# A change to a kernel

A Trainium2 kernel in raw Bass. Each change is traced through the code before it is run; then its result is given, and at the end why.

## The inputs

From the reference program:

~~~python
kernel_name = 'mk_xattn_seq_d4_seqx_r4_b56f73'
~~~

The reference program's inputs, by name, type and shape:

~~~text
x: float32 [4, 512, 512]
ctx_2048: float32 [4, 1601, 512]
mask_BxS2_bf1: bool [4, 1601]
mask_Bx1xSxS2_ff0: float32 [4, 1, 512, 1601]
mask_BxS2_ik0: int32 [4, 1601]
L0_xattn_ln1_w: float32 [512]
L0_xattn_ln1_b: float32 [512]
L0_xattn_ln2_w: float32 [512]
L0_xattn_ln2_b: float32 [512]
L0_xattn_maa_x: float32 [512]
L0_xattn_maa_w1: float32 [512, 160]
L0_xattn_maa_w2: float32 [5, 32, 512]
L0_xattn_maa_stack: float32 [5, 512]
L0_xattn_time_decay: float32 [512]
L0_xattn_decay_w1: float32 [512, 64]
L0_xattn_decay_w2: float32 [64, 512]
L0_xattn_faaaa: float32 [32, 16]
L0_xattn_Wr: float32 [512, 512]
L0_xattn_Wk: float32 [512, 512]
L0_xattn_Wv: float32 [512, 512]
L0_xattn_Wg: float32 [512, 512]
L0_xattn_Wo: float32 [512, 512]
L0_xattn_gn_w: float32 [512]
L0_xattn_gn_b: float32 [512]
L0_xattn_ffn_maa_k: float32 [512]
L0_xattn_ffn_maa_r: float32 [512]
L0_xattn_ffn_Wk: float32 [512, 512]
L0_xattn_ffn_Wr: float32 [512, 512]
L0_xattn_ffn_Wv: float32 [512, 512]
L1_xattn_Wq: float32 [512, 512]
L1_xattn_Wk: float32 [512, 512]
L1_xattn_Wv: float32 [512, 512]
L1_xattn_Wo: float32 [512, 512]
L1_xattn_ln_gamma: float32 [512]
L1_xattn_ln_beta: float32 [512]
L1_xattn_gate: float32 [1]
L2_xattn_Wq: float32 [512, 512]
L2_xattn_bq: float32 [512]
L2_xattn_Wk: float32 [512, 128]
L2_xattn_bk: float32 [128]
L2_xattn_Wv: float32 [512, 128]
L2_xattn_bv: float32 [128]
L2_xattn_Wo: float32 [512, 512]
L2_xattn_bo: float32 [512]
L2_xattn_gamma: float32 [512]
L2_xattn_beta: float32 [512]
L3_xattn_q_w: float32 [512, 512]
L3_xattn_q_b: float32 [512]
L3_xattn_kv_w: float32 [512, 1024]
L3_xattn_kv_b: float32 [1024]
L3_xattn_out_w: float32 [512, 512]
L3_xattn_out_b: float32 [512]
L3_xattn_postnorm_w: float32 [512]
L3_xattn_mlp_w1: float32 [512, 2048]
L3_xattn_mlp_b1: float32 [2048]
L3_xattn_mlp_w2: float32 [2048, 512]
L3_xattn_mlp_b2: float32 [512]
~~~

## The kernel

This version passes the check below. Parts that the changes do not touch are left out, as marked.

~~~python
from contextlib import ExitStack
import concourse.bass as bass
from concourse import mybir
F32, F16 = mybir.dt.float32, mybir.dt.float16
U8, I32 = mybir.dt.uint8, mybir.dt.int32
ALU, ACT, AX = mybir.AluOpType, mybir.ActivationFunctionType, mybir.AxisListType
P = 128
B, T, E = 4, 512, 512
C = E // P
S2 = 1601
KT = 512
FULL, TAIL = S2 // KT, S2 % KT
HS = 16
MASKED = 32768.0
QUAD = 4
class Phase:
    def __init__(self, nc, ctx, tag):
        self.nc, self.ctx, self.tag, self.sems = nc, ctx, tag, []
    def sb(self, name, shape, dt=F32):
        return self.ctx.enter_context(self.nc.sbuf_tensor(f"{self.tag}_{name}", shape, dt))
    def ps(self, name, shape, dt=F32):
        return self.ctx.enter_context(self.nc.psum_tensor(f"{self.tag}_{name}", shape, dt))
# ... lines 23 to 34 left out
class Chain:
    def __init__(self, eng, sem):
        self.eng, self.sem, self.n = eng, sem, 0
    def __call__(self, ins):
        ins.then_inc(self.sem, 1)
# ... lines 40 to 51 stand in the diff
        ins.then_inc(self.product, 1)
        self.j += 1
class Drains:
    def __init__(self, nc, act, psum, product, drained):
        self.nc, self.act, self.psum, self.product, self.drained, self.j = nc, act, psum, product, drained, 0
    def __call__(self, out, func, m=P, n=T, **kw):
        self.act.wait_ge(self.product, self.j + 1)
        self.nc.scalar.activation(out, self.psum[0:m, self.j % 8, 0:n], func, **kw).then_inc(self.drained, 1)
        self.j += 1
def bc(ap, n):
    return ap.unsqueeze(1).broadcast_to([ap.shape[0], n, ap.shape[1]])
# ... lines 63 to 71 left out
    ph = Phase(nc, ctx, "const")
# ... lines 73 to 81 left out
def rwkv_inputs(nc, w, k):
    with ExitStack() as ctx:
        ph = Phase(nc, ctx, "mix")
        W = {n: Halves(ph.sb(n + "h", [P, C, E], F16), ph.sb(n + "l", [P, C, E], F16)) for n in ("Wk", "Wv", "Wr", "Wg")}
        w1 = ph.sb("w1", [P, C, 160])
# ... lines 87 to 114 left out
        psum = ph.ps("psum", [P, 8, T])
        small, product, drained, step = ph.sem("small"), ph.sem("product"), ph.sem("drained"), ph.sem("step")
        vrounded, vsplit, vstored = ph.sem("vrounded"), ph.sem("vsplit"), ph.sem("vstored")
        wloaded = {n: ph.sem(f"{n}_loaded") for n in ("w1", "w2", "dw", "Wk", "Wv", "Wr", "Wg")}
# ... lines 119 to 157 left out
        ends, total = {}, 0
        for b, what, part in order():
# ... lines 160 to 163 left out
        with nc.Block() as block:
            @block.sync
            def _(sp):
# ... lines 167 to 188 left out
                load_weight("w1", w1[:], chunked(w["maa_w1"]))
# ... lines 190 to 227 left out
            def _(pe):
                group = Banks(nc, pe, psum, product, drained)
                def mix_two(i, j):
                    for c in range(C):
# ... lines 232 to 234 left out
                        for n in (i, j):
                            r = slice(32 * n, 32 * n + 32)
                            nc.tensor.matmul(psum[:, group.j % 8, :], w2[r, f], th[r, :], start=True, stop=True,
# ... lines 238 to 240 left out
                def square_means():
                    if group.j >= 8:
                        pe.wait_ge(drained, group.j - 7)
                    for j in range(T // P):
                        ins = nc.tensor.matmul(psum[:, group.j % 8, j:j + 1], sq[:, 0, j * P:(j + 1) * P], k["mean"][:, 0:1],
# ... lines 246 to 248 left out
                def spread_rows():
                    if group.j >= 8:
                        pe.wait_ge(drained, group.j - 7)
                    for j in range(T // P):
                        ins = nc.tensor.matmul(psum[:, group.j % 8, j * P:(j + 1) * P], rowinv[:, j:j + 1].broadcast_to([P, P]),
# ... lines 254 to 256 left out
                for b, what, part in order():
# ... lines 258 to 266 left out
                    elif what == "lora":
                        if b == 0:
                            pe.wait_ge(wloaded["w1"], 16)
                        pe.wait_ge(shifted, b + 1)
                        group([(w1[:, c, 0:P], u[:, c, :]) for c in range(C)])
                        group([(w1[:, c, P:160], u[:, c, :]) for c in range(C)], m=32)
# ... lines 273 to 294 left out
                    else:
# ... lines 296 to 302 left out
                        for o in part:
                            group(split_pairs([(W[weight][:, c, o * P:(o + 1) * P], half[i][:, c, :]) for c in range(C)]))
            @block.scalar
            def _(act):
                drain = Drains(nc, act, psum, product, drained)
# ... lines 308 to 410 left out
            def _(dve):
# ... lines 412 to 440 left out
                def centre(b):
                    dve.wait_ge(drained, ends[b, "mean"])
                    nc.vector.tensor_tensor(x[b % 2][:], x[b % 2][:], bc(mean[:], C), ALU.subtract).then_inc(centred, 1)
# ... lines 444 to 517 left out
def norm_products(k, pe, group, x, squares, squared, n=T):
# ... lines 519 to 526 left out
def norm_steps(nc, dve, link, x, mean, centred_x, std, gamma, beta, out, drained, centred, mean_at, std_at, done, n=T):
    dve.wait_ge(drained, mean_at)
    nc.vector.tensor_tensor(centred_x[:, :, 0:n], x[:, :, 0:n], bc(mean[:, 0:n], C), ALU.subtract).then_inc(centred, 1)
# ... lines 530 to 536 left out
def split_store(sp, sem, w, name, b, rows, hi, lo, cols=slice(0, T)):
    n = cols.stop - cols.start if isinstance(cols, slice) else T
    for part, half in (("hi", hi), ("lo", lo)):
        dst = w[name + part].rearrange("(b c p) t -> b p c t", b=B, p=P)[b]
        sp.dma_start(dst[:, :, cols], half[:, :, 0:n]).then_inc(sem, 16)
def rwkv_outputs(nc, w, k):
    with ExitStack() as ctx:
        ph = Phase(nc, ctx, "ffn")
        WEIGHTS = ("Wo0", "ffn_Wk", "ffn_Wv", "ffn_Wr", "Wq1")
        split = lambda n, shape: Halves(ph.sb(n + "h", shape, F16), ph.sb(n + "l", shape, F16))
        W = {n: split(n, [P, C, E]) for n in WEIGHTS}
# ... lines 548 to 557 left out
        psum = ph.ps("psum", [P, 8, T])
        small, rows, product, drained, step = (ph.sem(n) for n in ("small", "rows", "product", "drained", "step"))
# ... lines 560 to 611 left out
        ends, count = {}, 0
        for b, what, part in order():
# ... lines 614 to 617 left out
        with nc.Block() as block:
# ... lines 619 to 667 left out
            def _(pe):
                group = Banks(nc, pe, psum, product, drained)
# ... lines 670 to 743 left out
            def _(act):
                drain = Drains(nc, act, psum, product, drained)
# ... lines 746 to 933 left out
            def _(dve):
# ... lines 935 to 968 left out
                def centre(b):
                    dve.wait_ge(drained, ends[b, "mean"])
                    nc.vector.tensor_tensor(o[:], x[b % 2][:], bc(mean[:], C), ALU.subtract).then_inc(centred, 1)
# ... lines 972 to 979 left out
                def scale_rows(b):
                    dve.wait_ge(drained, ends[b, "spread"])
                    nc.vector.tensor_tensor(o[:], o[:], bc(std[:], C), ALU.mult).then_inc(scaled, 1)
# ... lines 983 to 1071 left out
WSCALE = 32.0
class Halves:
    def __init__(self, hi, lo):
        self.hi, self.lo = hi, lo
    def __getitem__(self, at):
        return Halves(self.hi[at], self.lo[at])
def split_pairs(pairs):
    return [p for l, r in pairs for p in ((l.hi, r.hi), (l.hi, r.lo), (l.lo, r.hi))]
class Stretch:
    def __init__(self, t):
        self.t, self.b, self.i = t, t // TILES, t % TILES
        self.t0 = self.i * KT
        self.n = min(KT, S2 - self.t0)
        self.width = [min(P, self.n - P * m) for m in range(-(-self.n // P))]
        full = self.n == KT
        self.first = PRELUDE + self.b * LOOP + self.i * LONG
        self.steps = LONG if full else LOOP - LONG * (TILES - 1)
# ... lines 1089 to 1116 left out
def scan_and_keys(nc, w, k):
    with ExitStack() as ctx:
        ph = Phase(nc, ctx, "scan")
        STEPS, AFTER = B * C * HS, 8
        SR, ZR, VR, CR, PB = 4, 8, 4, 3, 5
# ... lines 1122 to 1124 left out
        ends, when, cost, count = {}, {}, {}, 0
# ... lines 1126 to 1150 left out
        W = {n: Halves(ph.sb(n + "h", [P, C, m], F16), ph.sb(n + "l", [P, C, m], F16))
# ... lines 1152 to 1156 left out
        hi, lo = ([ph.sb(f"{n}{i}", [P, C, KT], F16) for i in range(2)] for n in ("hi", "lo"))
# ... lines 1158 to 1169 left out
        psum = ph.ps("psum", [P, CR, KT])
        first, ready, pickready = ph.sem("first"), ph.sem("ready"), ph.sem("pickready")
# ... lines 1172 to 1175 left out
        product, drained, copied = ph.sem("product"), ph.sem("drained"), ph.sem("copied")
# ... lines 1177 to 1191 left out
        with nc.Block() as block:
            @block.sync
            def _(sp):
# ... lines 1195 to 1252 left out
                for part in range(2):
                    of = w["c_sel"].rearrange("(h d) s p -> d h s p", d=HS)[0:8, :, 0:8, :]
                    sp.dma_start(picked[64 * part:64 * part + 64], of).then_inc(first, 16)
                sp.dma_start(s0[:], w["state"].rearrange("b (c p) d -> p (b c) d", p=P)).then_inc(first, 16)
                sp.dma_start(bonus[:], column(w["faaaa"])).then_inc(first, 16)
                for n in vec:
                    sp.dma_start(vec[n][:], w[n]).then_inc(first, 16)
                for n in row:
                    sp.dma_start(row[n][:], w[n].unsqueeze(0)).then_inc(first, 16)
# ... lines 1262 to 1284 left out
            def _(pe):
# ... lines 1286 to 1355 left out
                pe.wait_ge(first, 16 * 9)
# ... lines 1357 to 1664 left out
def attention(nc, w, k, layer, add=False):
# ... lines 1666 to 1673 left out
    WITH_ONES = layer == 2
    BANKS = 1 if WITH_ONES else 2
    RING1, RING2 = (4, 3) if WITH_ONES else (3, 3)
# ... lines 1677 to 1682 left out
    NB = 3
    OUTS = QUAD if dh < 32 else 1
    NP = 2 if WITH_ONES else 3
    PH = QUAD - 1
    PADDS, DADDS = PH * (NT - 1), NT - 1
    with ExitStack() as ctx:
        ph = Phase(nc, ctx, f"att{layer}{'m' if add else ''}")
# ... lines 1690 to 1695 left out
        part = ph.sb("part", [P, QUAD * C, PIECES])
# ... lines 1697 to 1700 left out
        scores1 = ph.ps("scores1", [P, RING1, T])
# ... lines 1702 to 1713 left out
        shifted, masked, exped, mixdone, evacuated, normed, stored, step = (
            ph.sem(n) for n in ("shifted", "masked", "exped", "mixdone", "evacuated", "normed", "stored", "step"))
# ... lines 1716 to 1759 left out
        def run(j, steps, left=None):
            left = left if left is not None else steps + 2
# ... lines 1762 to 1767 left out
            with nc.Block() as block:
# ... lines 1769 to 1806 left out
                def _(pe):
                    seen1 = 0
                    for s, (p2, p1, _) in enumerate(plan):
                        def pass1():
# ... lines 1811 to 1813 left out
                            for u in range(UNITS + 1):
                                n = seen1 * (UNITS + 1) + u
                                if n >= RING1:
                                    pe.wait_ge(reduced, n - RING1 + 1)
# ... lines 1818 to 1829 left out
                        if p2:
# ... lines 1831 to 1834 left out
                            def shift(kt, h):
                                n = (s * NT + kt) * QUAD + h
                                kw = min(P, NK - kt * P)
                                if n >= RING2:
                                    pe.wait_ge(masked if add else exped, n - RING2 + 1)
# ... lines 1840 to 1842 left out
                            def mix(t):
                                kw = min(P, NK - t * P)
                                pe.wait_ge(exped, (s * NT + t + 1) * QUAD)
# ... lines 1846 to 1885 left out
                def _(act):
                    for s, (p2, p1, _) in enumerate(plan):
                        def top_row():
# ... lines 1889 to 1892 left out
                            nc.scalar.activation(topT[:], scores1[0:QUAD * C, slot, 0:P], ACT.Identity).then_inc(rounded, 1)
                        for kt in range(NT if p2 else 0):
# ... lines 1895 to 1902 left out
                            for h in range(QUAD):
# ... lines 1904 to 1906 left out
                                nc.scalar.activation(prob[g % NP][0:kw, h, :], src[0:kw, n % RING2, :], ACT.Exp).then_inc(exped, 1)
# ... lines 1908 to 1912 left out
                def _(pool):
                    for g in range(0 if BANKS == 1 else steps * NT):
# ... lines 1915 to 1920 left out
                        for h in range(PH):
                            n = s * PADDS + (kt - 1) * PH + h
                            pool.wait_ge(exped, g * QUAD + h + 1)
# ... lines 1924 to 1929 left out
                def _(dve):
# ... lines 1931 to 1945 left out
                    def add_up(s, kt):
                        g, kw, h = s * NT + kt, min(P, NK - kt * P), QUAD - 1
                        dve.wait_ge(exped, (g + 1) * QUAD)
# ... lines 1949 to 1956 left out
                    for s, (p2, p1, _) in enumerate(plan):
                        def pass1():
                            for u in range(UNITS):
# ... lines 1960 to 1964 left out
                                if add:
                                    if n >= RING1:
                                        dve.wait_ge(reduced, n - RING1 + 1)
# ... lines 1968 to 1985 left out
                        if p2 and add:
# ... lines 1987 to 1989 left out
                            for kt in range(NT):
# ... lines 1991 to 1993 left out
                                for h in range(QUAD):
                                    n = (s * NT + kt) * QUAD + h
                                    dve.wait_ge(shifted, n + 1)
                                    if n >= RING2:
                                        dve.wait_ge(exped, n - RING2 + 1)
# ... lines 1999 to 2040 left out
def cross_attention(nc, w, k, layer):
# ... lines 2042 to 2045 left out
    N = B * C
    G = N * NT
# ... lines 2048 to 2053 left out
    RING1, RING2, NB, NP = 3, 3, 4, 5
# ... lines 2055 to 2075 left out
    with ExitStack() as ctx:
        ph = Phase(nc, ctx, f"att{layer}")
# ... lines 2078 to 2082 left out
        part = [ph.sb(f"part{i}", [P, QUAD * C, PIECES]) for i in range(2)]
# ... lines 2084 to 2093 left out
        scores1 = ph.ps("scores1", [P, RING1, T])
# ... lines 2095 to 2102 left out
        shifted, exped, mixdone, dendone, padded, totalled = (
            ph.sem(n) for n in ("shifted", "exped", "mixdone", "dendone", "padded", "totalled"))
        sumsout, denout, totalout = ph.sem("sumsout"), ph.sem("denout"), ph.sem("totalout")
# ... lines 2106 to 2111 left out
        with nc.Block() as block:
# ... lines 2113 to 2192 left out
            def _(pe):
# ... lines 2194 to 2203 left out
                def turn(q):
                    b = take(("top", q), rounded, q + 1)
                    pe.wait_ge(maxed, q + 1)
                    nc.tensor.transpose(scores1[0:QUAD * C, b, 0:P], top[q % 2][:], k["ident"][:]).then_inc(turned, 1)
# ... lines 2208 to 2223 left out
                def shift(s, kt, h):
                    n = (s * NT + kt) * QUAD + h
                    if n >= RING2:
                        pe.wait_ge(exped, n - RING2 + 1)
# ... lines 2228 to 2230 left out
                def mix(s, kt):
                    g = s * NT + kt
                    if kt == 0:
                        pe.wait_ge(vloaded[s % 2], 16 * VLOADS * (s // 2 + 1))
                        if s:
                            pe.wait_ge(sumsout, s)
                    pe.wait_ge(exped, (g + 1) * QUAD)
# ... lines 2238 to 2287 left out
            def _(act):
                def drain(s):
# ... lines 2290 to 2293 left out
                    nc.scalar.activation(sums_sb[i][:], sums[:], ACT.Identity).then_inc(sumsout, 1)
# ... lines 2295 to 2303 left out
                def drain_total(s):
                    act.wait_ge(totalled, s + 1)
                    nc.scalar.activation(total_sb[s % 2][:], scores1[:, bank["total", s], :], ACT.Identity).then_inc(totalout, 1)
                def round_top(q):
# ... lines 2308 to 2310 left out
                    nc.scalar.activation(topT[q % 2][:], scores1[0:QUAD * C, bank["top", q], 0:P], ACT.Identity).then_inc(rounded, 1)
# ... lines 2312 to 2315 left out
                for g in range(G):
# ... lines 2317 to 2329 left out
                    for h in range(QUAD):
                        n = g * QUAD + h
                        act.wait_ge(shifted, n + 1)
                        nc.scalar.activation(prob[g % NP][0:kw(kt), h, :], scores2[0:kw(kt), n % RING2, :], ACT.Exp).then_inc(exped, 1)
# ... lines 2334 to 2341 left out
            def _(pool):
# ... lines 2343 to 2348 left out
                def normalise(s):
                    i = s % 2
                    pool.wait_ge(broadcast, 16 * (s + 1))
                    pool.wait_ge(sumsout, s + 1)
# ... lines 2353 to 2355 left out
                for g in range(G):
# ... lines 2357 to 2364 left out
                    pool.wait_ge(exped, g * QUAD + heads.stop)
# ... lines 2366 to 2375 left out
            def _(dve):
# ... lines 2377 to 2382 left out
                def reduce(p):
# ... lines 2384 to 2388 left out
                    nc.vector.reduce_max(part[q % 2][:, hc, piece:piece + 1], scores1[:, bank["piece", p], 0:PIECE], AX.X).then_inc(reduced, 1)
# ... lines 2390 to 2410 left out
def queries_and_grouped(nc, w, k):
    dh, NK = HS, S2
    NT = -(-NK // P)
    N = B * 8
    G = N * NT
    HALF = [("hi", "hi"), ("hi", "lo"), ("lo", "hi")]
    TOP = len(HALF) * dh
    SIDES, EACH = 2, QUAD // 2
# ... lines 2419 to 2421 left out
    RING1, RING2, NB, NP = 2, 3, 4, 4
# ... lines 2423 to 2435 left out
    ends = {}
    for e, (what, b) in enumerate(order()):
        ends[what, b] = (e + 1) * C
# ... lines 2439 to 2446 left out
    with ExitStack() as ctx:
        ph = Phase(nc, ctx, "att2")
# ... lines 2449 to 2452 left out
        part = [ph.sb(f"part{i}", [P, SIDES, EACH * C, PIECES]) for i in range(2)]
# ... lines 2454 to 2463 left out
        W = {n: split(n + "_", [P, C, E]) for n in WEIGHTS}
# ... lines 2465 to 2469 left out
        scores1 = ph.ps("scores1", [P, RING1, SIDES, T])
        lower = ph.ps("lower", [P, RING2 + 1, T])
        scores2, sums = lower[:, 0:RING2, :], lower[:, RING2, :]
        small, wloaded = ph.sem("small"), [ph.sem(f"wloaded{i}") for i in range(2)]
        product, drained, step = ph.sem("product"), ph.sem("drained"), ph.sem("step")
# ... lines 2475 to 2483 left out
        shifted, exped, mixdone, sumsout = (ph.sem(n) for n in ("shifted", "exped", "mixdone", "sumsout"))
# ... lines 2485 to 2489 left out
        with nc.Block() as block:
            @block.sync
            def _(sp):
# ... lines 2493 to 2525 left out
                def fold(s):
                    i = s % 2
                    sp.wait_ge(sumsout, s + 1)
# ... lines 2529 to 2597 left out
            def _(pe):
# ... lines 2599 to 2608 left out
                def turn(q):
                    b = take(("top", q), rounded, q + 1)
                    pe.wait_ge(maxed, q + 1)
                    nc.tensor.transpose(scores1[0:QUAD * C, b, 0, 0:P], top[q % 2][:], k["ident"][:]).then_inc(turned, 1)
# ... lines 2613 to 2631 left out
                def shift(s, kt, h):
                    n = (s * NT + kt) * QUAD + h
                    if n >= RING2:
                        pe.wait_ge(exped, n - RING2 + 1)
# ... lines 2636 to 2639 left out
                def mix(s, kt, side):
# ... lines 2641 to 2645 left out
                    if kt == 0:
                        pe.wait_ge(vloaded[s % 2], 16 * VLOADS * (s // 2 + 1))
                        if s:
                            pe.wait_ge(sumsout, s)
                    pe.wait_ge(exped, (g + 1) * QUAD)
# ... lines 2651 to 2655 left out
                def project(j, weight, src, i):
                    if j > RING2:
                        pe.wait_ge(drained, j - RING2)
                    for c in range(C):
# ... lines 2660 to 2662 left out
                        three = split_pairs([(W[weight][:, c, i * P:(i + 1) * P], src[:, c, :])])
# ... lines 2664 to 2706 left out
            def _(act):
                def drain(s):
# ... lines 2709 to 2713 left out
                    nc.scalar.activation(sums_sb[i][:], sums[:], ACT.Identity).then_inc(sumsout, 1)
                def round_top(q):
# ... lines 2716 to 2718 left out
                    nc.scalar.activation(topT[q % 2][:], scores1[0:QUAD * C, bank["top", q], 0, 0:P], ACT.Identity).then_inc(rounded, 1)
# ... lines 2720 to 2743 left out
                for what, b in order():
# ... lines 2745 to 2752 left out
                    for c in range(C):
                        act.wait_ge(product, j + 1)
                        if what == "out":
                            nc.scalar.activation(y[:, c, :], lower[:, j % (RING2 + 1), :], ACT.Identity, scale=gate[:]).then_inc(drained, 1)
                        else:
                            nc.scalar.activation(query[:, c, :], lower[:, j % (RING2 + 1), :], ACT.Identity,
# ... lines 2759 to 2772 left out
                for g in range(G):
# ... lines 2774 to 2778 left out
                    for h in range(QUAD):
                        n = g * QUAD + h
                        act.wait_ge(shifted, n + 1)
                        nc.scalar.activation(prob[g % NP][0:kw(kt), h, :], scores2[0:kw(kt), n % RING2, :], ACT.Exp).then_inc(exped, 1)
# ... lines 2783 to 2787 left out
            def _(pool):
                def normalise(s):
                    i = s % 2
                    pool.wait_ge(broadcast, 16 * (s + 1))
                    pool.wait_ge(sumsout, s + 1)
# ... lines 2793 to 2802 left out
            def _(dve):
                def reduce(p):
# ... lines 2805 to 2809 left out
                    nc.vector.reduce_max(part[q % 2][:, :, ec, piece], scores1[:, bank["unit", p], :, 0:PIECE], AX.X).then_inc(reduced, 1)
# ... lines 2811 to 2863 left out
                for g in range(G):
# ... lines 2865 to 2886 left out
    for part in ("hi", "lo"):
# ... lines 2888 to 2895 left out
        for part in ("hi", "lo"):
            dram(f"q{j}{part}", [B * E, T], F16)
    for j, rows in ((1, E), (2, P), (3, E)):
        for part in ("hi", "lo"):
            dram(f"k{j}{part}", [B * rows, S2], F16)
    for part in ("hi", "lo"):
# ... lines 2902 to 2910 left out
def between_1_2(nc, w, k):
    with ExitStack() as ctx:
        ph = Phase(nc, ctx, "mid1")
        W = {n: ph.sb(n, [P, C, E]) for n in ("Wo1", "Wq2")}
# ... lines 2915 to 2918 left out
        psum = ph.ps("psum", [P, 8, T])
        small, wloaded = ph.sem("small"), [ph.sem(f"wloaded{i}") for i in range(2)]
        product, drained, step = ph.sem("product"), ph.sem("drained"), ph.sem("step")
# ... lines 2922 to 2930 left out
        ends, count = {}, 0
# ... lines 2932 to 2934 left out
        with nc.Block() as block:
# ... lines 2936 to 2961 left out
            def _(pe):
                group = Banks(nc, pe, psum, product, drained)
# ... lines 2964 to 2977 left out
            def _(act):
                drain = Drains(nc, act, psum, product, drained)
# ... lines 2980 to 3010 left out
class Tail:
    def __init__(self, nc, ctx):
        ph = Phase(nc, ctx, "tail")
        half = lambda n: Halves(ph.sb(n + "h", [P, C, E], F16), ph.sb(n + "l", [P, C, E], F16))
        self.wo, self.w1, self.y = half("wo"), half("w1"), half("y")
        self.x3 = ph.sb("x3", [P, C, T])
        self.rest = ph.sb("rest", [P, 320], F32)
def latents_and_attention(nc, w, k, keep):
    dh = 32
    layer, latents = 3, T
    NK = latents + S2
    NT = -(-NK // P)
    N = B * C
    G = N * NT
# ... lines 3025 to 3030 left out
    RING1, RING2, NB, NP = 3, 3, 4, 5
# ... lines 3032 to 3039 left out
    counts_at = {max(kt for _, kt in units): j for j, units in enumerate(counts)}
    def counts_to_free(kt):
        return max([j + 1 for j, units in enumerate(counts) if min(t for _, t in units) <= kt], default=0)
# ... lines 3043 to 3062 left out
    ends, count = {}, 0
    for what, b, *part in order():
        count += 1 if what in ("mean", "std") else len(part[0]) if part else C
        ends[what, b] = count
# ... lines 3067 to 3074 left out
    with ExitStack() as ctx:
        ph = Phase(nc, ctx, f"att{layer}")
        with ExitStack() as early:
            K = [Phase(nc, early, f"att{layer}").sb(f"k{i}", [P, QUAD, NK], F16) for i in range(2)]
        tail = keep()
        Q = [ph.sb(f"q{i}", [P, QUAD, T], F16) for i in range(NB)]
        part = [ph.sb(f"part{i}", [P, QUAD * C, PIECES]) for i in range(2)]
# ... lines 3082 to 3084 left out
        with ExitStack() as first:
            mid = Phase(nc, first, "mid2")
            split = lambda n, shape: Halves(mid.sb(n + "h", shape, F16), mid.sb(n + "l", shape, F16))
            W = {n: split(n, [P, C, E]) for n in ("Wo2", "q_w3", "k_w3", "v_w3")}
# ... lines 3089 to 3091 left out
            hi, lo = ([mid.sb(f"{n}{i}", [P, C, T], F16) for i in range(2)] for n in ("hi", "lo"))
# ... lines 3093 to 3107 left out
        traw, te = ph.sb("traw", [P, C, E]), ph.sb("te", [P, C, T])
        with ExitStack() as early:
            tos = Halves(*(Phase(nc, early, f"att{layer}").sb(f"tos{n}", [P, C, T], F16) for n in "hl"))
        tsq = ph.sb("tsq", [P, C, T])
        tstd = ph.sb("tstd", [P, T])
        tvec = {n: ph.sb("t" + n, [P, C]) for n in ("out_b3", "postnorm_w3")}
        scores1 = ph.ps("scores1", [P, RING1, T])
        RING0 = RING2 + 2
        lower = ph.ps("lower", [P, RING0, T])
        scores2, sums, den = lower[:, 0:RING2, :], lower[:, RING2, :], lower[:, RING2 + 1, :]
        small, product, drained, step = ph.sem("small"), ph.sem("product"), ph.sem("drained"), ph.sem("step")
        wloaded = {n: ph.sem(f"{n}_loaded") for n in W}
        whigh, wlow, ohigh, osplit, yscaled, xhigh, xsplit = (
            ph.sem(n) for n in ("whigh", "wlow", "ohigh", "osplit", "yscaled", "xhigh", "xsplit"))
        oloaded, xstored = ([ph.sem(f"{n}{i}") for i in range(2)] for n in ("oloaded", "xstored"))
# ... lines 3123 to 3131 left out
        shifted, exped, mixdone, dendone, padded, totalled = (
            ph.sem(n) for n in ("shifted", "exped", "mixdone", "dendone", "padded", "totalled"))
        sumsout, denout, totalout = ph.sem("sumsout"), ph.sem("denout"), ph.sem("totalout")
# ... lines 3135 to 3140 left out
        twhigh, twlow, tohigh, tosplit, tproduct, tdrained, tresidual, tsquared, ttotalled, tscaled, tyhigh, tnormed, tstep = (
            ph.sem(n) for n in ("twhigh", "twlow", "tohigh", "tosplit", "tproduct", "tdrained", "tresidual", "tsquared",
                                "ttotalled", "tscaled", "tyhigh", "tnormed", "tstep"))
        recips = w["recips"]
        bank = {}
        with nc.Block() as block:
            @block.sync
            def _(sp):
# ... lines 3149 to 3169 left out
                def load_keys(s):
# ... lines 3171 to 3174 left out
                    for n, (qp, kp) in enumerate(HALF):
# ... lines 3176 to 3261 left out
                def start_tail():
                    sp.dma_start(traw[:], chunked(w["out_w3"])).then_inc(traised[0], 16)
                    for i in range(2):
                        sp.wait_ge(stored[i], 16 * C // 2)
                    sp.dma_start(te[:], rows_of(w["o3"], 0)).then_inc(toloaded, 16)
                    for n in tvec:
                        sp.dma_start(tvec[n][:], w[n]).then_inc(tsmall, 16)
                def load_tail():
                    sp.wait_ge(shifted, (N - 2) * NT * QUAD)
                    sp.dma_start(tail.x3[:], rows_of(w["x3"], 0)).then_inc(txloaded, 16)
                for s in range(N):
# ... lines 3273 to 3276 left out
                    if s == N - 1:
                        sp.wait_ge(twlow, C)
                        sp.dma_start(traw[:], chunked(w["mlp_w13"])[:, :, 0:E]).then_inc(traised[1], 16)
# ... lines 3280 to 3298 left out
            def _(pe):
                freed, taken = {}, 0
                def take(what, sem, value):
                    nonlocal taken
                    b = taken % RING1
# ... lines 3304 to 3309 left out
                def turn(q):
                    b = take(("top", q), rounded, q + 1)
                    pe.wait_ge(maxed, q + 1)
                    nc.tensor.transpose(scores1[0:QUAD * C, b, 0:P], top[q % 2][:], k["ident"][:]).then_inc(turned, 1)
                def pass1():
                    due = 0
                    for p in range(N * UNITS):
# ... lines 3317 to 3325 left out
                        nc.tensor.matmul(scores1[:, b, 0:PIECE], Q[i][0:TOP, h, c * P:(c + 1) * P], K[i][0:TOP, h, k0:k0 + PIECE],
# ... lines 3327 to 3331 left out
                def shift(s, kt, h):
                    n = (s * NT + kt) * QUAD + h
                    if n >= RING2:
                        pe.wait_ge(exped, n - RING2 + 1)
# ... lines 3336 to 3338 left out
                def mix(s, kt):
                    g = s * NT + kt
                    if kt == 0:
                        pe.wait_ge(vloaded[s % 2], 16 * VLOADS * (s // 2 + 1))
                        if s:
                            pe.wait_ge(sumsout, s)
                    pe.wait_ge(exped, (g + 1) * QUAD)
# ... lines 3346 to 3350 left out
                def count(s, j):
                    if j == 0 and s:
                        pe.wait_ge(denout, s)
                    for at, (h, t) in enumerate(counts[j]):
# ... lines 3355 to 3358 left out
                def total(s):
                    b = take(("total", s), totalout, s + 1)
                    pe.wait_ge(padded, (s + 1) * PADDS)
                    for h in range(QUAD):
                        ins = nc.tensor.matmul(scores1[32 * h:32 * h + 32, b, :], k["ones"][:, 0:32], acc[s % 2][:, h, :],
# ... lines 3364 to 3367 left out
                def group(pairs):
                    nonlocal issued, j
                    if j >= RING0:
                        pe.wait_ge(drained, j - RING0 + 1)
                    for i, (left, right) in enumerate(pairs):
                        ins = nc.tensor.matmul(lower[:, j % RING0, :], left, right, start=i == 0, stop=i == len(pairs) - 1)
# ... lines 3374 to 3378 left out
                def project(b, weight, src, part=range(C)):
                    if b == 0:
                        pe.wait_ge(wlow, list(W).index(weight) + 1)
                    for i in part:
                        group(split_pairs([(W[weight][:, c, i * P:(i + 1) * P], src[:, c, :]) for c in range(C)]))
                for what, b, *part in order():
# ... lines 3385 to 3398 left out
                    else:
                        if b == 0:
                            pe.wait_ge(wlow, 4)
                        for i in range(C):
                            group(split_pairs([(xs[b % 2][:, c, i * P:(i + 1) * P], W["v_w3"][:, c, :]) for c in range(C)]))
                def tail_out(i):
                    if i == 0:
                        pe.wait_ge(twlow, C)
                        pe.wait_ge(tosplit, C)
                    b = take(("tail", i), tdrained, i + 1)
                    pairs = split_pairs([(tail.wo[:, c, i * P:(i + 1) * P], tos[:, c, :]) for c in range(C)])
                    for n, (left, right) in enumerate(pairs):
                        ins = nc.tensor.matmul(scores1[:, b, :], left, right, start=n == 0, stop=n == len(pairs) - 1)
                    ins.then_inc(tproduct, 1)
                def tail_std():
                    pe.wait_ge(ttotalled, 1)
                    b = take(("tail", C), tdrained, C + 1)
                    nc.tensor.matmul(scores1[:, b, :], k["mean"][:], tsq[:, 0, :], start=True, stop=True).then_inc(tproduct, 1)
                pe.wait_ge(drained, GROUPS)
                for g in range(G + LAG):
                    s, kt = divmod(g, NT)
                    if g < G:
# ... lines 3421 to 3432 left out
                    while g < G and issued < pieces_by(g):
# ... lines 3434 to 3439 left out
                    if s == N - 1 and kt == TAIL_STD:
                        tail_std()
# ... lines 3442 to 3447 stand in the diff
                    i = s % 2
                    act.wait_ge(mixdone, (s + 1) * NT)
                    if s >= 2:
                        act.wait_ge(normed, s - 1)
                    nc.scalar.activation(sums_sb[i][:], sums[:], ACT.Identity).then_inc(sumsout, 1)
# ... lines 3453 to 3461 left out
                def drain_total(s):
                    act.wait_ge(totalled, s + 1)
                    nc.scalar.activation(total_sb[s % 2][:], scores1[:, bank["total", s], :], ACT.Identity).then_inc(totalout, 1)
                def round_top(q):
# ... lines 3466 to 3468 left out
                    nc.scalar.activation(topT[q % 2][:], scores1[0:QUAD * C, bank["top", q], 0:P], ACT.Identity).then_inc(rounded, 1)
                rounds = at = 0
                def drain_group(dst, func, **kw):
                    nonlocal rounds, at
                    act.wait_ge(product, at + 1)
                    nc.scalar.activation(dst, lower[:, at % RING0, :], func, **kw).then_inc(drained, 1)
# ... lines 3475 to 3540 left out
                def tail_weight_high(c):
                    act.wait_ge(traised[0], 16)
                    nc.scalar.activation(tail.wo.hi[:, c, :], traw[:, c, :], ACT.Identity, scale=WSCALE).then_inc(twhigh, 1)
                def tail_out_high(c):
                    act.wait_ge(toloaded, 16)
                    nc.scalar.activation(tos.hi[:, c, :], te[:, c, :], ACT.Identity).then_inc(tohigh, 1)
                def tail_drain(c):
                    act.wait_ge(tproduct, c + 1)
# ... lines 3549 to 3551 left out
                    nc.scalar.activation(te[:, c, :], scores1[:, bank["tail", c], :], ACT.Identity, scale=1.0 / WSCALE,
                                         bias=tvec["out_b3"][:, c:c + 1]).then_inc(tdrained, 1)
                def tail_square(c):
                    act.wait_ge(tresidual, c + 1)
                    act.wait_ge(tproduct, C)
                    nc.scalar.activation(tsq[:, c, :], te[:, c, :], ACT.Square).then_inc(tsquared, 1)
# ... lines 3558 to 3570 stand in the diff
                act.wait_ge(qstored, 32 * B)
                act.wait_ge(kstored, 32 * B)
                act.wait_ge(vstored, 16 * C * B)
                for g in range(G):
# ... lines 3575 to 3587 left out
                    for h in range(QUAD):
                        n = g * QUAD + h
                        act.wait_ge(shifted, n + 1)
                        nc.scalar.activation(prob[g % NP][0:kw(kt), h, :], scores2[0:kw(kt), n % RING2, :], ACT.Exp).then_inc(exped, 1)
# ... lines 3592 to 3600 left out
                        for c in range(2, C):
                            tail_out_high(c)
                    if s == N - 1 and kt - 1 in TAIL_OUT:
# ... lines 3604 to 3613 stand in the diff
                def fold_sums(s):
                    i = s % 2
                    pool.wait_ge(gathered, 80 * (s + 1))
# ... lines 3617 to 3619 left out
                def normalise(s):
                    i = s % 2
                    pool.wait_ge(broadcast, 16 * (s + 1))
                    pool.wait_ge(sumsout, s + 1)
# ... lines 3624 to 3626 left out
                for g in range(G):
# ... lines 3628 to 3632 left out
                    if kt == 0:
                        continue
                    heads = summed_heads(kt)
                    pool.wait_ge(exped, g * QUAD + heads.stop)
# ... lines 3637 to 3646 left out
            def _(dve):
                for i in range(2):
                    nc.vector.memset(K[i][MASK:MASK + 1, :, 0:latents], 0.0).then_inc(cleared, 1)
                def reduce(p):
# ... lines 3651 to 3655 left out
                    nc.vector.reduce_max(part[q % 2][:, hc, piece:piece + 1], scores1[:, bank["piece", p], 0:PIECE], AX.X).then_inc(reduced, 1)
# ... lines 3657 to 3666 left out
                    nc.vector.reciprocal(recip[i][:], folded[i][:, 0, :]).then_inc(inverted, 1)
                link = Chain(dve, step)
                def tail_weight_low(c):
# ... lines 3670 to 3675 stand in the diff
                def tail_residual(c):
                    dve.wait_ge(tdrained, c + 1)
                    dve.wait_ge(txloaded, 16)
                    nc.vector.tensor_tensor(te[:, c, :], te[:, c, :], tail.x3[:, c, :], ALU.add).then_inc(tresidual, 1)
                tlink = Chain(dve, tstep)
                def tail_total():
                    dve.wait_ge(tsquared, C)
                    tlink(nc.vector.tensor_tensor(tsq[:, 0:2, :], tsq[:, 0:2, :], tsq[:, 2:C, :], ALU.add))
                    nc.vector.tensor_tensor(tsq[:, 0, :], tsq[:, 0, :], tsq[:, 1, :], ALU.add).then_inc(ttotalled, 1)
# ... lines 3685 to 3694 stand in the diff
                def weight_low(j):
                    n, stage = stages[j]
# ... lines 3697 to 3704 left out
                def finish_dense(what, b):
# ... lines 3706 to 3711 left out
                    elif what == "mean":
                        nc.vector.tensor_tensor(y[:], x[:], bc(mean[:], C), ALU.subtract).then_inc(centred, 1)
                        dve.wait_ge(squared, b + 1)
                        total_chunks(sq)
                    elif what == "std":
                        dve.wait_ge(squared, b + 1)
                        link(nc.vector.reciprocal(std[:], std[:]))
                        nc.vector.tensor_tensor(y[:], y[:], bc(std[:], C), ALU.mult).then_inc(yscaled, 1)
# ... lines 3720 to 3769 left out
                for g in range(G):
# ... lines 3771 to 3782 left out
                        for c in range(C):
                            tail_weight_low(c)
# ... lines 3785 to 3801 stand in the diff
        w1, w2 = [tail.w1] + [half(f"w1_{j}", [P, C, E]) for j in range(1, PARTS)], half("w2", [P, F, E])
        stage = [ph.sb(f"stage{i}", [P, C, E]) for i in range(2)]
        vec = {n: ph.sb(n, [P, m]) for n, m in (("mlp_b13", F), ("out_b3", C), ("postnorm_w3", C), ("mlp_b23", C))}
        o, x3 = [ph.sb(f"o{i}", [P, C, T]) for i in range(2)], [tail.x3, ph.sb("x3_1", [P, C, T])]
        os_, h = half("os", [P, C, T]), half("h", [P, F, T])
        x, sq, e = (ph.sb(n, [P, C, T]) for n in ("x", "sq", "e"))
        hf = [ph.sb(f"hf{i}", [P, T]) for i in range(4)]
        std = ph.sb("std", [P, T])
        psum = ph.ps("psum", [P, 8, T])
        small, product, drained, step = ph.sem("small"), ph.sem("product"), ph.sem("drained"), ph.sem("step")
        staged = [ph.sem(f"staged{i}") for i in range(2)]
        whigh, wlow = ph.sem("whigh"), ph.sem("wlow")
        oloaded, xloaded = ([ph.sem(f"{n}loaded{i}") for i in range(2)] for n in ("o", "x"))
        ohigh, osplit, residual, squared, totalled, scaled, yhigh, normed, hsplit, summed = (
# ... lines 3816 to 3819 left out
        for j in range(1, PARTS):
            pieces.append((w1[j], chunked(w["mlp_w13"])[:, :, j * E:(j + 1) * E]))
# ... lines 3822 to 3824 left out
        def order():
            for b in range(B):
                yield b, "w1", range(F)
# ... lines 3828 to 3833 left out
        ends, count = {}, 0
        for b, what, part in order():
            count += len(part)
            ends[b, what] = count
        with nc.Block() as block:
            @block.sync
            def _(sp):
# ... lines 3841 to 3863 left out
                    if b + 2 < B:
                        load(b + 2)
                for i in range(2):
# ... lines 3867 to 3873 stand in the diff
                        for i in part:
                            group(split_pairs([(wo[:, c, i * P:(i + 1) * P], os_[:, c, :]) for c in range(C)]))
                    elif what == "std":
                        pe.wait_ge(totalled, b)
                        group([(k["mean"][:], sq[:, 0, :])])
                    elif what == "w1":
# ... lines 3880 to 3886 stand in the diff
                    else:
                        if b == 0:
                            pe.wait_ge(wlow, len(pieces))
                        pe.wait_ge(hsplit, F * (b + 1))
                        for i in part:
                            group(split_pairs([(w2[:, f, i * P:(i + 1) * P], h[:, f, :]) for f in range(F)]))
            @block.scalar
            def _(act):
# ... lines 3895 to 3902 stand in the diff
                    return ins
                def weight_high(n):
                    act.wait_ge(staged[n % 2], 16 * (n // 2 + 1))
                    nc.scalar.activation(pieces[n][0].hi[:], stage[n % 2][:], ACT.Identity, scale=WSCALE).then_inc(whigh, 1)
# ... lines 3907 to 3913 stand in the diff
                    if what == "out":
                        if b >= 2:
                            act.wait_ge(summed, b - 1)
# ... lines 3917 to 3927 left out
                    elif what == "w1":
# ... lines 3929 to 3944 left out
            def _(dve):
# ... lines 3946 to 3963 left out
                def normalise(b):
                    dve.wait_ge(drained, ends[b, "std"])
                    link(nc.vector.reciprocal(std[:], std[:]))
                    nc.vector.tensor_tensor(x[:], x[:], bc(std[:], C), ALU.mult).then_inc(scaled, 1)
# ... lines 3968 to 3971 left out
                def hidden_low(b, f):
                    n = F * b + f
                    dve.wait_ge(drained, ends[b, "w1"] - F + f + 1)
# ... lines 3975 to 4021 left out
def layout(inputs):
# ... lines 4023 to 4053 left out
    for j, n in enumerate("kv"):
# ... lines 4055 to 4080 left out
~~~

## The check

Each version is built for the chip and then run in the instruction-level simulator with its race detector on. The run must end, and the outputs must be finite and agree with the reference within bounds. A version can fail by a data race, a semaphore race, a deadlock, NaN or inf, wrong values, a read of memory that it has not written, or a refusal by the build. The simulator fills memory that was never written with NaN and refuses most reads of bytes that still belong to an earlier tile.

## Change 1, to the kernel above

~~~diff
--- before.py
+++ after.py
@@ -40,12 +40,13 @@
         self.n += 1
         self.eng.wait_ge(self.sem, self.n)
 class Banks:
-    def __init__(self, nc, pe, psum, product, drained):
-        self.nc, self.pe, self.psum, self.product, self.drained, self.j = nc, pe, psum, product, drained, 0
+    def __init__(self, nc, pe, psum, product, drained, first=0, given=0):
+        self.nc, self.pe, self.psum, self.product, self.drained, self.j = nc, pe, psum, product, drained, given
+        self.first = first
     def __call__(self, pairs, m=P, n=T):
         if self.j >= 8:
             self.pe.wait_ge(self.drained, self.j - 7)
-        out = self.psum[0:m, self.j % 8, 0:n]
+        out = self.psum[0:m, (self.j + self.first) % 8, 0:n]
         last = len(pairs) - 1
         for i, (lhsT, rhs) in enumerate(pairs):
             ins = self.nc.tensor.matmul(out, lhsT, rhs, start=i == 0, stop=i == last)
@@ -3442,6 +3443,17 @@
                 for _ in one:
                     pass
                 total(N - 1)
+                pe.wait_ge(twlow, 2 * C)
+                pe.wait_ge(exped, G * QUAD)
+                pe.wait_ge(sumsout, N)
+                for i in range(C):
+                    for c in range(C):
+                        pe.wait_ge(tnormed, c + 1)
+                        three = split_pairs([(tail.w1[:, c, i * P:(i + 1) * P], tail.y[:, c, :])])
+                        for n, (left, right) in enumerate(three):
+                            ins = nc.tensor.matmul(lower[:, i, :], left, right, start=c == 0 and n == 0,
+                                                   stop=c == C - 1 and n == len(three) - 1)
+                    ins.then_inc(tproduct, 1)
             @block.scalar
             def _(act):
                 def drain(s):
@@ -3558,13 +3570,14 @@
                 def tail_root():
                     act.wait_ge(tproduct, C + 1)
                     nc.scalar.activation(tstd[:], scores1[:, bank["tail", C], :], ACT.Sqrt, bias=k["eps6"][:]).then_inc(tdrained, 1)
-                def tail_high():
-                    act.wait_ge(tscaled, 1)
-                    for c in range(C):
+                def tail_high(part):
+                    for c in part:
+                        act.wait_ge(tscaled, c + 1)
                         nc.scalar.activation(tail.y.hi[:, c, :], te[:, c, :], ACT.Identity,
                                              scale=tvec["postnorm_w3"][:, c:c + 1]).then_inc(tyhigh, 1)
+                def tail_next_high(c):
                     act.wait_ge(traised[1], 16)
-                    nc.scalar.activation(tail.w1.hi[:], traw[:], ACT.Identity, scale=WSCALE).then_inc(twhigh, 1)
+                    nc.scalar.activation(tail.w1.hi[:, c, :], traw[:, c, :], ACT.Identity, scale=WSCALE).then_inc(twhigh, 1)
                 act.wait_ge(halved, 2 * B)
                 for i in range(2):
                     act.wait_ge(xstored[i], 16 * B // 2)
@@ -3604,10 +3617,13 @@
                         tail_drain(TAIL_OUT.index(kt - 1))
                     if s == N - 1 and kt - 5 in TAIL_OUT:
                         tail_square(TAIL_OUT.index(kt - 5))
+                    if s == N - 1 and 12 <= kt < 12 + C:
+                        tail_next_high(kt - 12)
                 tail_root()
                 drain(N - 1)
+                tail_high(range(0, 2))
                 drain_total(N - 1)
-                tail_high()
+                tail_high(range(2, C))
                 add_bias(N - 1)
             @block.gpsimd
             def _(pool):
@@ -3670,6 +3686,10 @@
                     dve.wait_ge(twhigh, c + 1)
                     nc.vector.scalar_tensor_tensor(tail.wo.lo[:, c, :], traw[:, c, :], WSCALE, tail.wo.hi[:, c, :],
                                                    ALU.mult, ALU.subtract).then_inc(twlow, 1)
+                def tail_next_low(c):
+                    dve.wait_ge(twhigh, C + c + 1)
+                    nc.vector.scalar_tensor_tensor(tail.w1.lo[:, c, :], traw[:, c, :], WSCALE, tail.w1.hi[:, c, :],
+                                                   ALU.mult, ALU.subtract).then_inc(twlow, 1)
                 def tail_out_low(c):
                     dve.wait_ge(tohigh, c + 1)
                     nc.vector.tensor_tensor(tos.lo[:, c, :], te[:, c, :], tos.hi[:, c, :], ALU.subtract).then_inc(tosplit, 1)
@@ -3685,10 +3705,11 @@
                 def tail_scale():
                     dve.wait_ge(tdrained, C + 1)
                     tlink(nc.vector.reciprocal(tstd[:], tstd[:]))
-                    nc.vector.tensor_tensor(te[:], te[:], bc(tstd[:], C), ALU.mult).then_inc(tscaled, 1)
+                    for c in range(C):
+                        nc.vector.tensor_tensor(te[:, c, :], te[:, c, :], tstd[:], ALU.mult).then_inc(tscaled, 1)
                 def tail_low():
                     for c in range(C):
-                        dve.wait_ge(tscaled, 1)
+                        dve.wait_ge(tscaled, c + 1)
                         dve.wait_ge(tyhigh, c + 1)
                         nc.vector.scalar_tensor_tensor(tail.y.lo[:, c, :], te[:, c, :], tvec["postnorm_w3"][:, c:c + 1],
                                                        tail.y.hi[:, c, :], ALU.mult, ALU.subtract).then_inc(tnormed, 1)
@@ -3785,17 +3806,18 @@
                     if s == N - 2 and kt == NT - 1:
                         for c in range(C):
                             tail_out_low(c)
+                for c in range(C):
+                    tail_next_low(c)
                 tail_scale()
+                tail_low()
                 invert(N - 1)
-                tail_low()
-                dve.wait_ge(twhigh, C + 1)
-                nc.vector.scalar_tensor_tensor(tail.w1.lo[:], traw[:], WSCALE, tail.w1.hi[:], ALU.mult, ALU.subtract).then_inc(twlow, 1)
         ph.renew()
 def final(nc, w, k, out, tail):
     with ExitStack() as ctx:
         ph = Phase(nc, ctx, "mlp")
         F = 4 * E // P
         PARTS = 4
+        GIVEN, FIRST_BANK = C, 3
         WEIGHT_AT = {0: 0, 1: 1, 4: 2, 6: 3, 9: 4, 11: 5, 13: 6}
         half = lambda n, shape: Halves(ph.sb(n + "h", shape, F16), ph.sb(n + "l", shape, F16))
         wo, y = tail.wo, tail.y
@@ -3867,7 +3889,7 @@
                     sp.wait_ge(stored[i], 16 * B // 2)
             @block.tensor
             def _(pe):
-                group = Banks(nc, pe, psum, product, drained)
+                group = Banks(nc, pe, psum, product, drained, FIRST_BANK, GIVEN)
                 for b, what, part in order():
                     if what == "out":
                         pe.wait_ge(osplit, b)
@@ -3880,7 +3902,9 @@
                         if b:
                             pe.wait_ge(normed, C * b)
                         for i in part:
-                            if b == 0 and i >= C:
+                            if b == 0 and i < GIVEN:
+                                continue
+                            if b == 0:
                                 pe.wait_ge(wlow, i // C)
                             cols = slice(i % C * P, (i % C + 1) * P)
                             group(split_pairs([(w1[i // C][:, c, cols], y[:, c, :]) for c in range(C)]))
@@ -3895,8 +3919,9 @@
                 j = 0
                 def drain(out, func, then=True, **kw):
                     nonlocal j
-                    act.wait_ge(product, j + 1)
-                    ins = nc.scalar.activation(out, psum[:, j % 8, :], func, **kw)
+                    if j >= GIVEN:
+                        act.wait_ge(product, j + 1 - GIVEN)
+                    ins = nc.scalar.activation(out, psum[:, (j + FIRST_BANK) % 8, :], func, **kw)
                     if then:
                         ins.then_inc(drained, 1)
                         j += 1
@@ -3907,7 +3932,7 @@
                 def o_high(b):
                     act.wait_ge(oloaded[b % 2], 16 * ((b + 1) // 2))
                     if b >= 2:
-                        act.wait_ge(product, ends[b - 1, "out"])
+                        act.wait_ge(product, ends[b - 1, "out"] - GIVEN)
                     nc.scalar.activation(os_.hi[:], o[b % 2][:], ACT.Identity).then_inc(ohigh, 1)
                 act.wait_ge(small, 16 * len(vec))
                 for b, what, part in order():
~~~

### Trace

1. The diff, in order.
 - `Banks`: adds `first` (bank rotation) and `given` (starting `j`).
 - PE end of `latents_and_attention`: 4 groups of 12 matmuls into `lower[:, 0..3, :]`; waits on `twlow`, `exped`, `sumsout`, `tnormed`; `tproduct` +4.
 - ACT: `tail_high(part)` waits `tscaled` per chunk; `tail_next_high(c)` splits the `tail.w1.hi` write.
 - ACT loop: `tail_next_high` at kt 12..15 of the last head step; `tail_high` is divided around `drain_total`.
 - DVE: `tail_next_low(c)`, per-chunk `tail_scale` and `tail_low`, new order at the end.
 - `final`: `GIVEN, FIRST_BANK = 4, 3`; PE skips `i < GIVEN` at b 0; `drain` and `o_high` shift their `product` counts.

2. PSUM places. `scores1` has `RING1` = 3 banks and is declared first; `lower` has `RING0 = RING2 + 2` = 5. Together they fill the 8 banks, so with ascending allocation `lower[:, i]` is bank 3+i. In `final`, `psum` is `[P, 8, T]`, and result j is read at `(j + FIRST_BANK) % 8`: j = 0..3 gives banks 3..6. They agree. Each output is 512 fp32, one bank.

3. Are banks 3..6 free when PE writes them? `lower[:, 0:3]` is `scores2`; its readers are the Exp activations, 272*4 = 1088 in all (NT = ceil(2113/128) = 17, G = 272), and `pe.wait_ge(exped, G * QUAD)` covers every one. `lower[:, 3]` is `sums`, read by `drain(s)` with `sumsout`; `pe.wait_ge(sumsout, N)` covers the drain of step 15. `den`, `lower[:, 4]`, is not touched. Earlier PE writers are on the same queue, and the Trainium skill's PSUM page states that matmuls start and complete in program order. `drain_total` reads a `scores1` bank, so no bank is shared with it. Closed by the two waits.

4. Accumulation flags. `start=c == 0 and n == 0` is true once per i, and `stop` once. The four groups are in four banks, so no `start` clears another group's bits.

5. Operands of the new matmuls. `tail.w1.hi` chunk c is ACT, `twhigh` C+c+1; `tail_next_low(c)` on DVE waits for it, and PE waits `twlow` 2C = 8. Count: four from `tail_weight_low`, four from `tail_next_low`. `tail.y.hi[c]` is ACT with `tyhigh`; `tail_low` waits `tyhigh` c+1 and increments `tnormed`; PE waits c+1 before using chunk c. The hi operands are thus ordered transitively. Left [128,128] F16, right [128,512] F16. The triples match `final`'s `w1[0][:, c, cols]` against `y[:, c, :]` for i = 0..3.

6. Is `tail.w1` still memory of `K` at kt 12? `tail = keep()` follows the exit of `early`, so it may share bytes with the first two `K` tensors. `load_tail` already fills `tail.x3` after `shifted` reaches `(N - 2) * NT * QUAD`, so this region is treated as free once steps 0..13 are shifted. ACT at step 15, kt 12 has passed `act.wait_ge(shifted, n + 1)` with n+1 above 15*17*4 = 1020, later than that bound of 952. The last definitions of the key ring are left out; the printed threshold agrees with the new write.

7. `traw`. The second load waits `twlow` C, hence all four wo halves are computed from the old contents. ACT waits `traised[1]` 16 for each chunk. Could ACT at kt 12 wait for a load that SP cannot reach? SP issues it in iteration N-1 after four lines that are left out and after iteration N-2's work. `fold`-type work for step 14 needs `drain(14)`, which ACT runs on finishing that step's mixes, apparently a small lag into step 15. The place of `add_bias(14)` in the ACT loop is left out, so a cycle there cannot be excluded from printed lines; nothing printed makes one.

8. End of the phase, by hand. DVE: four `tail_next_low` need `twhigh` 8, which ACT reaches at kt 15. `tail_scale` needs `tdrained` 5 from `tail_root`, which needs `tproduct` 5 from `tail_std`. ACT then runs `drain(15)` (mixes, all issued before PE's new waits; and `normed` 14), `tail_high` chunks 0 and 1 (`tscaled` 1, 2), `drain_total(15)` on `totalled` 16, then chunks 2 and 3. PE issues `total(N - 1)` before the new block, so `totalled` does not wait on the new matmuls. DVE's `tail_low` for chunks 2 and 3 waits for ACT behind `drain_total`; does that need `invert(15)`, now after it? `total` needs `padded`, from the sums in the loops; `drain` needs `normed` only of earlier steps. No ring: `invert(15)` then `normalise(15)` and `add_bias(15)` follow. Closed by `total(N - 1)` standing before the waits.

9. `tail_scale` per chunk: the reciprocal goes through `tlink`, which waits for itself; each product then increments `tscaled`. `tail_low` waits `tscaled` c+1 before it reads chunk c. ACT's `tail_high` waits the same value. The square reads of `te` finished before `ttotalled`, since `tail_total` waits `tsquared` C. Shapes `te[:, c, :]` and `tstd[:]` are both [128,512] in SBUF at partition 0.

10. `tproduct` ends at 9. Its waits are c+1, C and C+1, all increments from PE in order, and the values 6..9 come after waits which the same ACT queue has passed (`tnormed` depends on `tail_root`). No wait can be met by a wrong increment.

11. `final`, PE. `group.j` starts at 4; b 0, i = 4 goes to bank 7, then 0, 1, 2 for j = 5..7 with no wait. At j = 8 the bank is 3 and the wait is `drained` 1, which is the drain of j 0. j = 11 uses bank 6 and waits `drained` 4. Middle, j = 16: bank 3, last user j = 8, wait 9. The rotation is exact.

12. `final`, ACT. j = 0..3 skips the `product` wait; the data comes from the previous block, whose end already ordered `tail.w1` and `tail.y` for `final`. For j = 4 the wait is `product` 1, the first increment here. Every drained group still adds to `drained`, so `ends[b, "std"]` and `hidden_low`'s `ends[b, "w1"] - F + f + 1` stay right: f = 0 waits 1. With `then=False`, j does not move and the second read finds the same bank. `o_high` waits `ends[b - 1, "out"] - GIVEN`, the right total on `product`.

13. `wlow` for skipped groups: i = 4..15 wait 1..3, as earlier. Waits on `product` in left-out lines of `final`, if any, cannot be tested; the printed waits on it are both moved.

14. Does `psum` in `final` read bytes never written? Banks 3..6 were written in full by PE on 128 partitions, through `lower`. The new tensor is another name for the same addresses. Stack allocation here issues no instruction that clears memory; `ph.renew()` is not shown. `tail` itself keeps its allocation, while `lower` does not, so this relies on the simulator tracking bytes, not names. VectorE and ScalarE can read PSUM.

15. Weighing. No printed line gives a race, a miscount or a ring. The riskiest access is ACT's read of banks 3..6 in `final`, closed by `(j + FIRST_BANK) % 8` matching `lower[:, i, :]` and by the block boundary. Residual risks are the reuse of PSUM under another name, and SP's position when ACT waits `traised[1]` at kt 12. The forecast is a pass.

Verdict before the run: it passes the check (chance of passing: 75 in 100).

### Result

The version read memory that it had not written, or went out of bounds.

~~~text
RuntimeError: Attempt to read data for psum tensor mlp_psum (id: 18) accessed memory that's potentially conflicting with
  - att3_lower (line 22, 
~~~

## Trying a fix

Steps 12 and 14 miss this fault. The message, cut after "(line 22,", says a read of `mlp_psum` hit memory conflicting with `att3_lower`; id 18 is that of `mlp_psum`, and line 22 is the `enter_context` in `Phase.ps`. The new PE block writes groups 0 to 3 to `lower[:, i, :]`, banks 3 to 6. `latents_and_attention` then closes, and `final` allocates `psum` over those banks. PE skips `i < GIVEN`, so ACT's first drain reads bank 3 through a tensor that has written nothing there. The `continue` exposed this. The repair can carry the results in one live allocation. `Tail` already carries `w1` and `y`, so it can own all 8 banks, with `scores1` and `lower` as views. Shrinking `psum` or recomputing the groups would undo the handover. No other printed read crosses phases under a new name.

~~~diff
--- before.py
+++ after.py
@@ -3017,4 +3017,5 @@
         self.x3 = ph.sb("x3", [P, C, T])
         self.rest = ph.sb("rest", [P, 320], F32)
+        self.psum = ph.ps("psum", [P, 8, T])
 def latents_and_attention(nc, w, k, keep):
     dh = 32
@@ -3113,7 +3114,7 @@
         tstd = ph.sb("tstd", [P, T])
         tvec = {n: ph.sb("t" + n, [P, C]) for n in ("out_b3", "postnorm_w3")}
-        scores1 = ph.ps("scores1", [P, RING1, T])
         RING0 = RING2 + 2
-        lower = ph.ps("lower", [P, RING0, T])
+        scores1 = tail.psum[:, 0:RING1, :]
+        lower = tail.psum[:, RING1:RING1 + RING0, :]
         scores2, sums, den = lower[:, 0:RING2, :], lower[:, RING2, :], lower[:, RING2 + 1, :]
         small, product, drained, step = ph.sem("small"), ph.sem("product"), ph.sem("drained"), ph.sem("step")
@@ -3830,5 +3831,5 @@
         hf = [ph.sb(f"hf{i}", [P, T]) for i in range(4)]
         std = ph.sb("std", [P, T])
-        psum = ph.ps("psum", [P, 8, T])
+        psum = tail.psum
         small, product, drained, step = ph.sem("small"), ph.sem("product"), ph.sem("drained"), ph.sem("step")
         staged = [ph.sem(f"staged{i}") for i in range(2)]
~~~

`Tail` outlives both phases, so the bytes read at bank `(j + FIRST_BANK) % 8` belong to the tensor PE wrote; `lower[:, i, :]` is bank 3 + i by construction. The PSUM total stays 3 + 5 = 8 banks. Indexing a view again already works for `scores2`. Remaining risks are a PSUM tensor still live when `keep()` runs, a left-out use of `scores1` that needs a tensor, and a later fault in `final` that the stop concealed. A pass is likely. Chance of passing: 85 in 100.

The patched version passed the check.

The run confirms the one-owner repair; the patched version was not run on a chip. It gives the handover one owner, which satisfies the check; the engine instructions are likely unchanged, so for the chip the patch likely mends nothing and only quiets the check. The overlap stays; the 8 banks stay reserved as long as `Tail` lives. That "ACT's first drain" made the read is likely, not printed. That `Tail` outlives both phases rests on left-out code, but the pass supports it. The printed code shows no other place to mend.

## Why change 1 failed

A value left in on-chip memory should be read through the allocation that holds it, since this check refuses most other reads. The rule comes from the check's text, by which the simulator refuses most reads of bytes that still belong to an earlier tile. Before the change, `final` computed all its w1 groups into its own `psum`, so none of these results crossed the phases in PSUM. The chip has no tensor names, and the PSUM page says data persists even across executes: if the addresses coincide, likely only the checker objects.

The trace in hindsight. Step 14 asked the deciding question and left it on an assumption: "this relies on the simulator tracking bytes, not names". The refusal shows that a read through the new name is not accepted, so the assumption was false. The check's own paragraph says that ownership matters. Step 2, which holds, had shown the same banks reached first as `lower` and then as `psum`, two `ph.ps` tensors; step 11 starts `group.j` at 4, so the first four results get no write in `final`. Step 14 also noted that `tail` "keeps its allocation, while `lower` does not", which points both to the refusal and to the repair.

Step 12 took the skipped groups' data as simply coming "from the previous block". Step 15 called the read closed by matching indices and the block boundary; neither hands the bytes to the new tensor. It listed the reuse of PSUM under another name as a residual risk, yet the verdict rated a pass at 75.

To carry over. When a change leaves a result in SBUF or PSUM for a later phase to read, check that the later phase reads it through the allocation that was written. A new tensor may reuse the addresses, but most reads through it of bytes that only the earlier tensor wrote are refused by this simulator.
